# A change to a kernel

A Trainium2 kernel in raw Bass. Each change is traced through the code before it is run; then its result is given, and at the end why.

## The inputs

From the reference program:

~~~python
kernel_name = 'mk_macaron_d4_jaxref_r8_d9d932'
~~~

The reference program's inputs, by name, type and shape:

~~~text
L0_attn_x: float32 [4, 512, 128]
L0_attn_qkv_w: float32 [384, 128]
L0_attn_qkv_b: float32 [384]
L0_attn_proj_w: float32 [128, 128]
L0_attn_proj_b: float32 [128]
L0_attn_rel_pos_emb: float32 [255, 128]
L0_ffn_gate_w: float32 [8, 128]
L0_ffn_w1: float32 [8, 128, 512]
L0_ffn_b1: float32 [8, 512]
L0_ffn_w2: float32 [8, 512, 128]
L0_ffn_b2: float32 [8, 128]
L1_attn_Wq1: float32 [64, 128]
L1_attn_Wk1: float32 [64, 128]
L1_attn_Wq2: float32 [128, 128]
L1_attn_Wk2: float32 [128, 128]
L1_attn_Wv: float32 [128, 128]
L1_attn_Wo: float32 [128, 128]
L1_attn_bo: float32 [128]
L1_ffn_gate_weight: float32 [8, 128]
L1_ffn_w_gate: float32 [8, 64, 128]
L1_ffn_w_up: float32 [8, 64, 128]
L1_ffn_w_down: float32 [8, 128, 64]
L1_ffn_ws_gate: float32 [128, 128]
L1_ffn_ws_up: float32 [128, 128]
L1_ffn_ws_down: float32 [128, 128]
L2_attn_W_in: float32 [128, 256]
L2_attn_b_in: float32 [256]
L2_attn_W_out: float32 [128, 128]
L2_attn_b_out: float32 [128]
L2_ffn_w_gate: float32 [8, 128]
L2_ffn_w_in: float32 [8, 512, 128]
L2_ffn_w_out: float32 [8, 128, 512]
L3_attn_ln_gamma: float32 [128]
L3_attn_ln_beta: float32 [128]
L3_attn_W_qkv: float32 [384, 128]
L3_attn_b_qkv: float32 [384]
L3_attn_W_out: float32 [128, 128]
L3_attn_b_out: float32 [128]
L3_ffn_wg: float32 [128, 8]
L3_ffn_w1: float32 [8, 128, 512]
L3_ffn_b1: float32 [8, 512]
L3_ffn_w2: float32 [8, 512, 128]
L3_ffn_b2: float32 [8, 128]
~~~

## The kernel

This version passes the check below. Parts that the changes do not touch are left out, as marked.

~~~python
from contextlib import ExitStack
import concourse.bass as bass
from concourse import mybir
# ... lines 4 to 9 stand in the diff
AX = mybir.AxisListType.X
P = 128
B, T, D = 4, 512, 128
TOKENS = B * T
TILES = TOKENS // P
GROUP = T // P
E = 8
HID = 512
CH = HID // P
HEADS, HD = 16, 8
EPS = 1e-5
CAP0 = -(-5 * TOKENS // (4 * E))
# ... lines 22 to 27 stand in the diff
        return g.spent[-1][1]
    return sem
def clear_semaphores(g, kept=()):
    g.nc.clear_and_free_semaphores([s for name, s in g.spent if name not in kept])
    g.nc.all_engine_barrier(sem_only=True)
    g.spent[:] = [(name, s) for name, s in g.spent if name in kept]
class LayerNormSems:
    def __init__(self, sem, twice=False, gate=None):
        self.stats, self.moments, self.var_eps = sem("ln_stats"), sem("ln_moments"), sem("ln_var_eps")
        self.rstd, self.xn = sem("ln_rstd"), sem("ln_rows")
        self.xnt_psum, self.xnt = sem("ln_rows_transposed"), sem("ln_columns")
        self.twice = twice
        self.gate = gate
        if gate is not None:
            self.logits_psum, self.logits = sem("ln_logits_psum"), sem("ln_logits")
        if twice:
            self.outer = LayerNormSems(lambda n: sem("outer_" + n))
            self.summed = sem("ln_summed")
# ... lines 46 to 52 left out
def ln_moments(g, v, s, b):
# ... lines 54 to 58 left out
    nc.vector.tensor_scalar(g.var_eps[:, GROUP * b:GROUP * (b + 1)],
                            g.moments[:, GROUP * b:GROUP * (b + 1), 1],
                            EPS, None, ALU.add).then_inc(s.var_eps, 1)
# ... lines 62 to 66 left out
def ln_rows(g, v, s, b, src=None):
    src = g.x if src is None else src
    v.wait_ge(s.rstd, b + 1)
    for i in range(GROUP * b, GROUP * (b + 1)):
        g.nc.vector.tensor_scalar(g.xn[:, i, 0:D], src[:, i, 0:D], g.moments[:, i, 0:1],
                                  g.rstd[:, i:i + 1], ALU.subtract, ALU.mult).then_inc(s.xn, 1)
def ln_outer(g, v, s, b):
    ln_rows(g, v, s.outer, b)
    v.wait_ge(s.outer.xn, GROUP * (b + 1))
    tiles = slice(GROUP * b, GROUP * (b + 1))
    g.nc.vector.tensor_tensor(g.x[:, tiles, :], g.x[:, tiles, :], g.xn[:, tiles, 0:D], ALU.add).then_inc(s.summed, 1)
# ... lines 78 to 81 left out
def ln_transpose(g, pe, s, b, bank, one_bank=False):
    pe.wait_ge(s.xn, GROUP * (b + 1))
    if one_bank and b >= 1:
        pe.wait_ge(s.xnt if s.gate is None else s.logits, b)
    for j in range(GROUP):
        mm = g.nc.tensor.transpose(bank[:, j * P:(j + 1) * P], g.xn[:, GROUP * b + j, 0:D], g.ident[:])
    mm.then_inc(s.xnt_psum, 1)
def ln_columns(g, act, s, b, bank):
    act.wait_ge(s.xnt_psum, b + 1)
    dst = g.xnt[:, b * T:(b + 1) * T]
# ... lines 92 to 102 left out
        mm = g.nc.tensor.matmul(bank[:, j * E:(j + 1) * E], g.xnt[:, i * P:(i + 1) * P], s.gate, start=True, stop=True)
# ... lines 104 to 122 left out
def write_untaken(g, queue, mixtures):
    for n in mixtures:
        rows = g.dispatched[n]
        queue.dma_start(rows.rearrange("(p j) d -> p j d", p=P),
                        g.untaken[:, None, :].to_broadcast([P, rows.shape[0] // P, D + 1])).then_inc(g.untaken_written[n], 16)
def zero_returned(g, queue, half):
    rows = g.returned[half * TOKENS:(half + 1) * TOKENS, :]
    queue.dma_start(rows.rearrange("(p j) d -> p j d", p=P),
                    g.untaken[:, None, 0:D].to_broadcast([P, TILES, D])).then_inc(g.returned_zeroed, 16)
def setup(g, beside):
    nc = g.nc
    with ExitStack() as ctx:
        sem = semaphores(g, "setup")
        loaded = [sem(f"x_loaded{b}") for b in range(B)]
        small_loaded, made, ident_made, masked = sem("small_loaded"), sem("made"), sem("ident_made"), sem("masks")
        ln = LayerNormSems(sem, gate=g.gates[:, 0, :])
        block = ctx.enter_context(nc.Block(no_gpsimd_drain=True))
        @block.sync
        def _(sp):
# ... lines 142 to 146 left out
            beside.load(sp)
# ... lines 148 to 150 left out
            zero_returned(g, sp, 0)
            sp.wait_ge(small_loaded, 16 * 5)
        @block.tensor
        def _(pe):
# ... lines 155 to 168 stand in the diff
            nc.vector.memset(g.neg_half[:], -0.5)
            nc.vector.memset(g.untaken[:], 0.0).then_inc(made, 1)
            v.wait_ge(made, 1)
            nc.vector.memset(g.untaken[:, D:D + 1], OUT_OF_BOUNDS).then_inc(made, 1)
            for e in range(E):
                nc.vector.memset(g.rev[:, :, e], float(E - e))
            beside.fill_lines(v)
# ... lines 176 to 183 left out
        def _(pool):
            n = [0]
            def after(ins):
                n[0] += 1
                ins.then_inc(masked, 1)
                pool.wait_ge(masked, n[0])
            nc.gpsimd.memset(g.ident[:], 0.0).then_inc(ident_made, 1)
            pool.wait_ge(ident_made, 1)
            nc.gpsimd.affine_select(out=g.ident[:], in_=g.ident[:], compare_op=ALU.not_equal, fill=1.0,
                                    base=0, pattern=[[-1, P]], channel_multiplier=1).then_inc(ident_made, 1)
            pool.wait_ge(ident_made, 2)
# ... lines 195 to 208 stand in the diff
                after(nc.gpsimd.affine_select(out=chunks, in_=chunks, compare_op=ALU.not_equal, fill=1.0,
                                              base=-part * E, pattern=[[-2, E // 2], [-1, 2], [0, P // 2]], channel_multiplier=1))
            after(nc.gpsimd.memset(g.mask_kq[:], 0.0))
            after(nc.gpsimd.affine_select(out=g.mask_kq[:], in_=g.mask_kq[:], compare_op=ALU.is_ge, fill=MASKED,
                                          base=0, pattern=[[1, P]], channel_multiplier=-1))
            after(nc.gpsimd.memset(g.mask_qk[:], 0.0))
            after(nc.gpsimd.affine_select(out=g.mask_qk[:], in_=g.mask_qk[:], compare_op=ALU.is_ge, fill=MASKED,
                                          base=0, pattern=[[-1, P]], channel_multiplier=1))
# ... lines 217 to 220 left out
    v, tiles = g.nc.vector, scores.shape[1]
# ... lines 222 to 231 left out
class Routing:
    CHOOSE, PLACE = 5, 7
    def __init__(self, g, ctx, name, n, choices, cap):
        sem = semaphores(g, name)
        sb = lambda n, shape, dt=F32: ctx.enter_context(g.nc.sbuf_tensor(f"{name}_{n}", shape, dt))
        self.g, self.choices, self.cap = g, choices, cap
        self.slots, self.dispatched, self.untaken_written = E * cap, g.dispatched[n], g.untaken_written[n]
        self.step, self.chosen, self.counted, self.taken, self.slots_ready, self.scattered = (sem(n) for n in (
            "routing_step", "chosen", "ranks_counted", "ranks_taken", "slots", "scattered"))
        self.steps = 0
        picks = choices * TILES
        self.best, self.tie = sb("best", [P, choices, TILES]), sb("expert_from_last", [P, choices, TILES])
        self.hot = sb("onehot", [P, choices, TILES, E], BF16)
        self.work, self.rest = sb("route_work", [P, GROUP, E]), sb("rest_logits", [P, GROUP, E])
        self.product = sb("rank_products", [P, TILES, E])
        self.base, self.rank, self.keep = sb("base", [P, picks]), sb("rank", [P, picks]), sb("keep", [P, picks])
        self.slot, self.scatter_i = sb("slot", [P, picks]), sb("scatter_i", [P, picks], U32)
# ... lines 249 to 327 left out
    def scatter(self, pool, c, first, tiles, rows):
# ... lines 329 to 331 left out
        for k in range(first, first + tiles):
            at = c * TILES + k
# ... lines 334 to 338 left out
def moe_capacity(g, name, routing, routed, w1, b1, w2, b2, last=False, twice=False, gate=None, beside=None, prefetch=None,
# ... lines 340 to 342 left out
    full, rest = cap // P, cap % P
# ... lines 344 to 347 left out
    with ExitStack() as ctx:
        sem = semaphores(g, name)
        sb = lambda n, shape, dt=F32: ctx.enter_context(nc.sbuf_tensor(f"{name}_{n}", shape, dt))
# ... lines 351 to 386 left out
        def _(sp):
# ... lines 388 to 416 left out
            for b in range(B):
                for c in range(choices):
                    at = c * TILES + GROUP * b
# ... lines 420 to 473 left out
        def _(act):
# ... lines 475 to 478 left out
            if choices == 2:
                nc.scalar.copy(xn2[:, :, 0:D], g.xn[:, :, 0:D])
                nc.scalar.copy(xn2[:, :, D], g.token[:, TILES:2 * TILES]).then_inc(numbered, 1)
# ... lines 482 to 485 left out
            def copy_columns(e, i):
                act.wait_ge(dt_psum, e + 1)
                nc.scalar.copy(dt_sb[i][:], xnt_bank[i][:, 0:cap]).then_inc(dt_ready, 1)
            def hidden(e, i):
                for c in range(CH):
                    act.wait_ge(h_psum, CH * e + c + 1)
                    nc.scalar.activation(h_sb[i][:, c, :], h_bank[c][:, 0:cap], ACT.Relu,
                                         bias=b1_sb[:, bass.ds(e * CH + c, 1)]).then_inc(h_ready, 1)
# ... lines 494 to 498 left out
            hidden(E - 2, 0)
            copy_columns(E - 1, 1)
            hidden(E - 1, 1)
# ... lines 502 to 508 stand in the diff
        def _(v):
            n = [0]
            def after(ins):
                n[0] += 1
                ins.then_inc(route, 1)
                v.wait_ge(route, n[0])
            nc.vector.memset(g.spare[:], 0.0).then_inc(o_ready, 2)
            for b in to_route:
                routing.choose(v, 0, b)
# ... lines 518 to 522 left out
            if choices == 1:
                nc.vector.tensor_tensor(expd[:], logits[:], best[:, 0, :, None].to_broadcast([P, TILES, E]),
                                        ALU.subtract).then_inc(exp_in, 1)
# ... lines 526 to 528 left out
            else:
                nc.vector.tensor_tensor(expd[:, :, 0], best[:, 1, :], best[:, 0, :], ALU.subtract).then_inc(exp_in, 1)
# ... lines 531 to 537 left out
            for e in range(E):
# ... lines 539 to 549 left out
                nc.vector.tensor_tensor(o_sb[i][:, 0:full, :], o_bank[i][:, 0:full * D].rearrange("p (t d) -> p t d", d=D),
                                        b2_sb[:, e:e + 1, :].to_broadcast([P, full, D]), ALU.add).then_inc(o_ready, 1)
            def add_rows(b):
                v.wait_ge(returned[b], 16 * choices)
                for c in range(choices):
                    if c:
                        v.wait_ge(added, (choices * b + c) * GROUP)
                    for j in range(GROUP * b, GROUP * (b + 1)):
                        k = c * TILES + j
                        nc.vector.scalar_tensor_tensor(g.x[:, j, :], back[:, k, :], weight[:, k:k + 1],
                                                       g.x[:, j, :], ALU.mult, ALU.add).then_inc(added, 1)
# ... lines 561 to 595 left out
def ffn1(g, name, gate=None, prefetch=None, fill=()):
# ... lines 597 to 599 left out
    with ExitStack() as ctx:
        sem = semaphores(g, name)
        sb = lambda n, shape, dt=F32: ctx.enter_context(nc.sbuf_tensor(f"{name}_{n}", shape, dt))
# ... lines 603 to 605 left out
        weights_ready, turned, columns_ready = sem("combine_ready"), sem("combine_turned"), sem("combine_columns")
# ... lines 607 to 624 left out
        units = [(b, c) for b in range(B) for c in range(chunks)]
# ... lines 626 to 714 left out
            def after(ins):
                n[0] += 1
                ins.then_inc(route, 1)
                v.wait_ge(route, n[0])
# ... lines 719 to 773 left out
    def __init__(self, g, ctx, name, products):
        sem = semaphores(g, name)
        self.g, self.products = g, products
        self.loaded = [sem(f"loaded{i}") for i in range(2)]
        self.product, self.copied = sem("product"), sem("copied")
        self.w_in = ctx.enter_context(g.nc.sbuf_tensor(f"{name}_in", [P, 2, 4 * CH, D], F32))
        self.w_out = ctx.enter_context(g.nc.sbuf_tensor(f"{name}_out", [P, 2, 4 * CH, D], F32))
# ... lines 781 to 794 left out
    def copy(self, act, banks):
        for i in range(2):
            act.wait_ge(self.product, i + 1)
            self.g.nc.scalar.copy(self.products[:, i, :], banks[i][:]).then_inc(self.copied, 1)
def ffn2(g, name, products, gate=None, prefetch=None):
# ... lines 800 to 802 left out
        sb = lambda n, shape, dt=F32: ctx.enter_context(nc.sbuf_tensor(f"{name}_{n}", shape, dt))
# ... lines 804 to 817 left out
        units = [(b, u) for b in range(B) for u in order]
# ... lines 819 to 877 left out
            def after(ins):
                n[0] += 1
                ins.then_inc(route, 1)
                v.wait_ge(route, n[0])
# ... lines 882 to 935 left out
class RecurrenceWeights:
    def __init__(self, g, ctx):
        sb = lambda n, shape: ctx.enter_context(g.nc.sbuf_tensor(f"rec2_{n}", shape, F32))
        self.g, self.loaded = g, semaphores(g, "rec2")("weights_loaded")
        self.win, self.wout = sb("win", [P, 2 * D]), sb("wout", [P, D])
        self.bin, self.bout = sb("bin", [P, 2]), sb("bout", [P, D])
    def load(self, sp):
        a = self.g.a
        for dst, src in ((self.win, a["l2_win"]), (self.wout, a["l2_wout"]), (self.bin, a["l2_bin"]),
                         (self.bout, a["l2_bout"].partition_broadcast(P))):
            sp.dma_start(dst[:], src).then_inc(self.loaded, 16)
def recurrence2(g, name, weights, gate):
    nc, a = g.nc, g.a
    with ExitStack() as ctx:
        sem = semaphores(g, name)
        sb = lambda n, shape, dt=F32: ctx.enter_context(nc.sbuf_tensor(f"{name}_{n}", shape, dt))
# ... lines 952 to 993 left out
        def _(act):
            for b in range(B):
# ... lines 996 to 1000 left out
                nc.scalar.activation(sh[:, b % 2, :], hid_bank[b % 2][:], ACT.Sigmoid, bias=bin_sb[:, 1:2]).then_inc(sig, 1)
# ... lines 1002 to 1010 left out
        def _(v):
            n = [0]
            def after(ins):
                n[0] += 1
                ins.then_inc(step, 1)
                v.wait_ge(step, n[0])
            def add(b):
                v.wait_ge(y_psum, b + 1)
                rows = g.x[:, GROUP * b:GROUP * (b + 1), :]
# ... lines 1020 to 1022 left out
                nc.vector.tensor_tensor(rows, rows, out[:].rearrange("p (t d) -> p t d", d=D), ALU.add).then_inc(added, 1)
# ... lines 1024 to 1026 left out
            for b in range(B):
# ... lines 1028 to 1030 left out
                nc.vector.scalar_tensor_tensor(drive[:, b % 2, :], silu[:, b % 2, :], 0.1, sg[:, b % 2, :],
                                               ALU.mult, ALU.mult).then_inc(used, 1)
# ... lines 1033 to 1035 left out
                nc.vector.tensor_tensor_scan(states[:, b % 2, :], decay[:], drive[:, b % 2, :], 0.0,
                                             ALU.mult, ALU.add).then_inc(scanned, 1)
# ... lines 1038 to 1048 left out
GROUPS = 4
GH = HEADS // GROUPS
NG = B * GROUPS
RING = 4
# ... lines 1053 to 1058 stand in the diff
R1, R2 = 4, 8
KR = R1 * R2
MAX_AT1 = 3 * KR
K_ROWS1 = MAX_AT1 + MAX_PARTS
GROUP_ROWS = P // GROUPS
def slots():
# ... lines 1065 to 1076 stand in the diff
            "turned", "lined", "lines_stored", "tiled"))
# ... lines 1078 to 1085 stand in the diff
            sp.dma_start(self.tables[:, k, :], src).then_inc(self.loaded, 16)
    def fill_lines(self, v):
# ... lines 1088 to 1098 stand in the diff
                                ).then_inc(self.summed, 1)
        v.wait_ge(self.summed, 1)
# ... lines 1101 to 1130 stand in the diff
                      ).then_inc(self.tiled, 16)
class AttentionWeights:
    def __init__(self, g, ctx, kind):
        sb = lambda n, shape: ctx.enter_context(g.nc.sbuf_tensor(f"att{kind}_{n}", shape, F32))
        self.g, self.layer, self.projected_apart = g, f"l{kind}", kind != 1
        self.loaded = semaphores(g, f"att{kind}")("weights_loaded")
        self.wo, self.bo = sb("wo", [P, D]), sb("bo", [P, D])
        if self.projected_apart:
            self.wq, self.wk, self.wv = sb("wq", [P, P]), sb("wk", [P, P]), sb("wv", [P, P])
            self.bq, self.bk, self.bv = sb("bq", [P, 1]), sb("bk", [P, 1]), sb("bv", [P, D])
            self.loads = 16 * 8
        else:
            self.wqk = sb("wqk", [P, T])
            self.loads = 16 * 3
    def load(self, sp):
        part = lambda n: self.g.a[f"{self.layer}_{n}"]
# ... lines 1147 to 1151 left out
        for dst, src in pairs + [(self.wo, part("wo")), (self.bo, part("bo").partition_broadcast(P))]:
            sp.dma_start(dst[:], src).then_inc(self.loaded, 16)
def attention(g, name, kind, weights, gate, bias=None, routing=None):
    nc, a = g.nc, g.a
    causal = kind != 3
    split = kind != 1
    scale = HD ** -0.5 if split else KR ** -0.5
    first_query = [P * s if causal else 0 for s in range(GROUP)]
    width = [T - f for f in first_query]
    keys_seen = [P * (i + 1) if causal else T for i in range(GROUP)]
    units = [[0], [1, 3], [2]] if causal else [[0], [1], [2], [3]]
    row_units = [[3], [2, 0], [1]] if causal else [[0], [1], [2], [3]]
    offset, unit_at, at = {}, [], 0
    for u in units:
        unit_at.append(at)
        for s in u:
            offset[s], at = at, at + width[s]
    prob_width, U = at, len(units)
# ... lines 1170 to 1181 stand in the diff
        proj, taken, hi_ready, rem_ready, mid_ready, parts_ready = (sem(n) for n in (
            "projected", "projections_taken", "high_parts", "remainders", "middle_parts", "parts"))
        v_psum, v_ready = sem("values_psum"), sem("values")
        written, first_written = sem("terms_written"), sem("first_terms_written")
# ... lines 1186 to 1189 left out
        cols_psum, probs_ready = sem("columns_pass"), sem("probs")
# ... lines 1191 to 1203 left out
        columns = sb("columns", [P, T])
        if split:
            wq, wk, wv, bq, bk, bv = weights.wq, weights.wk, weights.wv, weights.bq, weights.bk, weights.bv
            bq_scaled, q_scaled = sb("bq_scaled", [P, 1]), sem("query_bias_scaled")
            rest = sb("qk", [P, 2, T])
            parts = sb("parts", [P, 2, PARTS, T], BF16)
            q_op, k_op = sb("queries", [P, RING, PAIRS, T], BF16), sb("keys", [P, RING, PAIRS, T], BF16)
            op_loads, max_loads = 4, 8
        else:
# ... lines 1213 to 1215 left out
            rest = sb("rest", [P, 2, 2, T])
            parts = sb("parts", [P, 2, 2, PARTS, T], BF16)
# ... lines 1218 to 1221 left out
        rows_bank = lambda k: 2 * (k % 2)
        cols_bank = 4
        o_bank, misc_bank = g.bank[6], g.bank[7]
        block = ctx.enter_context(nc.Block(no_gpsimd_drain=True))
# ... lines 1226 to 1241 left out
        def _(sp):
            def write_side(b, side, rows, done):
                dst = g.terms[b % 2][side]
# ... lines 1245 to 1272 left out
            def load_operands(G):
# ... lines 1274 to 1288 left out
                else:
                    sp.wait_ge(written, 32 * (G + 1))
                    stored = [g.terms[G % 2][side].rearrange("k (r j) t -> (k r) j t", j=GH) for side in range(2)]
                    part = lambda side, k: stored[side][KR * k:KR * (k + 1)]
                    sp.dma_start(q_op[0:KR, i, 0, :, :], part(0, 0)).then_inc(op_loaded[i], 16)
                    sp.dma_start(q_op[KR:3 * KR, i, 0, :, :], stored[0][0:2 * KR]).then_inc(op_loaded[i], 16)
                    sp.dma_start(q_op[0:3 * KR, i, 1, :, :], stored[0][0:3 * KR]).then_inc(op_loaded[i], 16)
                    sp.dma_start(k_op[0:KR, i, 0, :, :], part(1, 2)).then_inc(op_loaded[i], 16)
                    sp.dma_start(k_op[KR:3 * KR, i, 0, :, :], stored[1][KR:3 * KR]).then_inc(op_loaded[i], 16)
                    sp.dma_start(k_op[0:3 * KR, i, 1, :, :], stored[1][0:3 * KR]).then_inc(op_loaded[i], 16)
            def load_maxima(G):
                sp.wait_ge(max_turned, G + 1)
                i = G % RING
                for quarter in range(4):
                    queries = lambda rows: rows.rearrange("k p (t a c) -> k p t a c", t=GROUP, a=4)[:, :, :, quarter, :]
                    if split:
                        for r in range(2):
                            at = 32 * quarter + GH * r
                            sp.dma_start(queries(q_op[HALF * r + MAX_AT:HALF * r + K_ROWS, i, :, :]),
                                         max_t[at:at + GH, G % 2, :]).then_inc(max_loaded[G % 2], 16)
                    else:
                        at = 32 * quarter
                        sp.dma_start(queries(q_op[MAX_AT1:K_ROWS1, i, 1, :, :]),
                                     max_t[at:at + MAX_PARTS * GH, G % 2, :]).then_inc(max_loaded[G % 2], 16)
# ... lines 1313 to 1324 left out
        def _(pe):
# ... lines 1326 to 1330 left out
            def rows_unit(G, p, u):
# ... lines 1332 to 1334 left out
                c0 = 0
                for t in row_units[u]:
                    query, w = slice(t * P, (t + 1) * P), keys_seen[t]
                    for r in range(2):
                        dst = g.psum[:, rows_bank(k) + r, c0:c0 + w]
                        if split:
                            half = slice(HALF * r, HALF * r + MAX_AT)
                            mm = nc.tensor.matmul(dst, q_op[half, i, p, query], k_op[half, i, p, 0:w],
                                                  start=c0 == 0, stop=kind == 3, skip_group_check=True)
                        else:
                            j = 2 * p + r
                            nc.tensor.matmul(dst, q_op[0:3 * KR, i, 0, j, query], k_op[0:3 * KR, i, 0, j, 0:w],
                                             start=c0 == 0, stop=False, skip_group_check=True)
                    c0 += w
                if kind == 3:
                    mm.then_inc(rows_psum, 1)
            def rows_bias(G, p, u):
                k, c0 = G * X + p * U + u, 0
# ... lines 1353 to 1365 stand in the diff
                i, k, j = G % RING, 2 * (G * X + p * U + u) + r, 2 * p + r
                if k >= 2:
                    pe.wait_ge(probs_ready, k - 1)
                c0 = 0
                for s in units[u]:
                    dst = g.psum[:, cols_bank + r, c0:c0 + width[s]]
                    key, query = slice(s * P, (s + 1) * P), slice(first_query[s], T)
                    if split:
                        half = slice(HALF * r, HALF * r + K_ROWS)
                        mm = nc.tensor.matmul(dst, k_op[half, i, p, key], q_op[half, i, p, query],
                                              start=c0 == 0, stop=kind == 3, skip_group_check=True)
                    else:
                        nc.tensor.matmul(dst, k_op[0:3 * KR, i, 0, j, key], q_op[0:3 * KR, i, 0, j, query],
                                         start=c0 == 0, stop=False, skip_group_check=True)
                        nc.tensor.matmul(dst, k_op[0:K_ROWS1, i, 1, j, key], q_op[0:K_ROWS1, i, 1, j, query],
                                         start=False, stop=False, skip_group_check=True)
# ... lines 1382 to 1398 stand in the diff
                b = G // GROUPS
                if s == 0:
                    pe.wait_ge(probs_ready, 2 * X * (G + 1))
# ... lines 1402 to 1404 left out
                for j in range(GH):
                    mm = nc.tensor.matmul(o_bank[VW * j:VW * (j + 1), first_query[s]:T],
                                          values[:, b % 2, s, GH * (G % GROUPS) + j, :],
# ... lines 1408 to 1440 left out
            def first_projections():
                pe.wait_ge(loaded, weights.loads)
# ... lines 1443 to 1451 left out
            def first_tiles():
                pe.wait_ge(loaded, weights.loads)
# ... lines 1454 to 1466 left out
            def split_turn(n, b, q, turn):
# ... lines 1468 to 1491 left out
            def outer_turn(n, b, q, turn):
# ... lines 1493 to 1518 left out
            for n, b, q in slots():
                C, R = 0 <= n < NG, 0 <= n + 2 < NG
# ... lines 1521 to 1526 left out
                for x in range(X):
                    p, u = divmod(x, U)
                    if R:
                        rows_unit(n + 2, p, u)
                    if C:
                        if x == 0:
                            pe.wait_ge(max_loaded[n % 2], 16 * max_loads * (n // 2 + 1))
                        for r in range(2):
# ... lines 1535 to 1549 stand in the diff
                p, u = divmod(x, U)
                w = sum(width[s] for s in units[u])
                for r in range(2):
                    act.wait_ge(cols_psum, 2 * (G * X + x) + r + 1)
                    if G >= 2 and x == 0 and r == 0:
                        act.wait_ge(o_psum, G - 1)
                    nc.scalar.activation(probs[:, G % 2, 2 * p + r, unit_at[u]:unit_at[u] + w],
                                         g.psum[:, cols_bank + r, 0:w], ACT.Exp).then_inc(probs_ready, 1)
            def copy_context(G):
# ... lines 1559 to 1561 left out
                nc.scalar.copy(context_t[:], o_bank[:]).then_inc(o_copied, 1)
            def copy_columns(b):
# ... lines 1564 to 1566 left out
                nc.scalar.copy(columns[:], misc_bank[:]).then_inc(c_ready, 1)
            def first_parts():
                for side in range(2):
                    act.wait_ge(taken, side + 1)
                    nc.scalar.copy(parts[:, side, 0, :], rest[:, side, :]).then_inc(hi_ready, 1)
                for side in range(2):
                    act.wait_ge(rem_ready, side + 1)
                    nc.scalar.copy(parts[:, side, 1, :], rest[:, side, :]).then_inc(mid_ready, 1)
# ... lines 1575 to 1580 left out
            def take_tile(b, t):
# ... lines 1582 to 1588 left out
                nc.scalar.copy(pj[:, b % 2, t, HEADS * R1:T], bank[:, HEADS * R1:T]).then_inc(taken, 1)
            def take_outer(G, side, bank):
# ... lines 1591 to 1593 left out
                nc.scalar.copy(rest[:, G % 2, side, :], bank[:]).then_inc(outer_taken, 1)
            def middle_outer(G, side):
                act.wait_ge(rem_ready, 2 * G + side + 1)
                nc.scalar.copy(parts[:, G % 2, side, 1, :], rest[:, G % 2, side, :]).then_inc(mid_ready, 1)
            def split_turn(n, b, q, turn):
# ... lines 1599 to 1614 left out
            def outer_turn(n, b, q, turn):
# ... lines 1616 to 1659 left out
        def _(v):
            steps, max_steps = [0], [0]
            def after(ins):
                steps[0] += 1
                ins.then_inc(norm_step, 1)
                v.wait_ge(norm_step, steps[0])
            def row_maxima(G, x):
                p, u = divmod(x, U)
                k, c0 = G * X + x, 0
# ... lines 1669 to 1675 left out
            def split_maxima(G):
# ... lines 1677 to 1679 left out
                if split:
                    best = maxima[:, G % 2, :, :].rearrange("q t (p r) -> q t p r", r=2)
                    part = lambda k: max_parts[:, :, 0:2 * GH].rearrange("q t (r k p) -> q k t p r", r=2, k=MAX_PARTS)[:, k]
# ... lines 1683 to 1812 left out
        def _(pool):
# ... lines 1814 to 1842 left out
            def add_bias(b):
                rows = g.x[:, GROUP * b:GROUP * (b + 1), :]
# ... lines 1845 to 1892 left out
class Shared:
    def __init__(self, nc, a, out):
        sb = lambda n, shape, dt=F32: nc.alloc_sbuf_tensor(n, shape, dt)
        self.nc = nc
        self.a, self.out = a, out
        self.spent = []
        self.x = sb("x_rows", [P, TILES, D])
        self.xn = sb("normalised_rows", [P, TILES, D + 1])
        self.xnt = sb("normalised_columns", [P, TOKENS])
        self.gates = sb("gates", [P, 4, E])
        self.logits = sb("logits", [P, TILES, E])
        self.gamma_beta = sb("gamma_beta", [P, 2])
        self.untaken = sb("untaken", [P, D + 1])
        self.token_i = sb("token_numbers_i", [P, 2 * TILES], U32)
        self.token = sb("token_numbers", [P, 2 * TILES])
        self.expert_selector = sb("expert_selector", [P, E // 2, P], BF16)
        self.stats = sb("stats", [P, TILES, 6])
        self.moments = sb("moments", [P, TILES, 2])
        self.var_eps = sb("var_eps", [P, TILES])
# ... lines 1912 to 1918 stand in the diff
        self.mask_kq = sb("mask_kq", [P, P], BF16)
        self.mask_qk = sb("mask_qk", [P, P], BF16)
        self.rev = sb("rev", [P, TILES, E])
        self.tie = sb("tie", [P, TILES])
        self.spare = sb("spare", [P, 1])
        self.psum = nc.alloc_psum_tensor("psum", [P, 8, T], F32)
# ... lines 1925 to 1931 stand in the diff
        self.untaken_written = [nc.alloc_semaphore(f"untaken_written{n}") for n in range(4)]
        self.returned_zeroed = nc.alloc_semaphore("returned_zeroed")
def program(nc, a, out, wanted=range(12)):
    g = Shared(nc, a, out)
    gate = [g.gates[:, layer, :] for layer in range(4)]
    route = lambda ctx, n, name, choices, cap: Routing(g, ctx, name, n, choices, cap)
    mixture = lambda name, layer, routing, routed, **more: moe_capacity(
        g, name, routing, routed, a[layer + "_w1"], a[layer + "_b1"], a[layer + "_w2"], a[layer + "_b2"], **more)
    with nc.sbuf_tensor("products2", [P, 2, 4 * D], F32) as products:
        with ExitStack() as routes:
# ... lines 1942 to 1955 stand in the diff
        with ExitStack() as ctx:
            weights = AttentionWeights(g, ctx, 1)
            ffn1(g, "ffn1_0", prefetch=weights)
            attention(g, "att1", 1, weights, gate[1])
        ffn1(g, "ffn1_1", gate[2], fill=(2, 3))
        clear_semaphores(g)
        with ExitStack() as ctx:
            weights = RecurrenceWeights(g, ctx)
            ffn2(g, "ffn2_0", products, prefetch=weights)
# ... lines 1965 to 1967 left out
    with ExitStack() as routes:
        first, second = route(routes, 2, "route3_0", 2, CAP3), route(routes, 3, "route3_1", 2, CAP3)
        with ExitStack() as ctx:
            weights = AttentionWeights(g, ctx, 3)
# ... lines 1972 to 1989 left out
    for layer, w, bias, wo, bo in (("l0", "L0_attn_qkv_w", "L0_attn_qkv_b", "L0_attn_proj_w", "L0_attn_proj_b"),
                                   ("l3", "L3_attn_W_qkv", "L3_attn_b_qkv", "L3_attn_W_out", "L3_attn_b_out")):
# ... lines 1992 to 2024 left out
~~~

## The check

Each version is built for the chip and then run in the instruction-level simulator with its race detector on. The run must end, and the outputs must be finite and agree with the reference within bounds. A version can fail by a data race, a semaphore race, a deadlock, NaN or inf, wrong values, a read of memory that it has not written, or a refusal by the build. The simulator fills memory that was never written with NaN and refuses most reads of bytes that still belong to an earlier tile.

## Change 1, to the kernel above

~~~diff
--- before.py
+++ after.py
@@ -4,6 +4,7 @@
 from concourse.bass import IndirectOffsetOnAxis
 F32 = mybir.dt.float32
 BF16 = mybir.dt.bfloat16
+F16 = mybir.dt.float16
 U32 = mybir.dt.uint32
 ALU = mybir.AluOpType
 ACT = mybir.ActivationFunctionType
@@ -22,6 +23,7 @@
 CAP3 = 2 * -(-TOKENS // E)
 OUT_OF_BOUNDS = 1.0e6
 MASKED = -1.0e30
+F16_LEAST = -65504.0
 def semaphores(g, name):
     def sem(n):
         g.spent.append((name, g.nc.alloc_semaphore(f"{name}_{n}")))
@@ -155,14 +157,14 @@
             pe.wait_ge(ident_made, 2)
             pe.wait_ge(small_loaded, 16 * 5)
             ln_transpose_and_logits(g, pe, ln, range(B), lambda b: g.bank[b])
-            pe.wait_ge(masked, 1)
+            pe.wait_ge(masked, 2)
             beside.turn(pe, g.bank[B])
         @block.scalar
         def _(act):
             ln_columns_and_logits(g, act, ln, range(B), lambda b: g.bank[b])
             beside.copy_lines(act, g.bank[B])
             beside.store_lines(act)
-            act.wait_ge(masked, 7)
+            act.wait_ge(masked, 6)
             nc.scalar.copy(g.xn[:, :, D], g.token[:, 0:TILES])
         @block.vector
         def _(v):
@@ -195,14 +197,16 @@
             for b in range(B):
                 ln_rstd(g, pool, ln, b)
             after(nc.gpsimd.tensor_copy(g.identb[:], g.ident[:]))
-            after(nc.gpsimd.memset(g.flipb[:], 0.0))
-            after(nc.gpsimd.affine_select(out=g.flipb[:], in_=g.flipb[:], compare_op=ALU.not_equal, fill=1.0,
-                                          base=1 - P, pattern=[[1, P]], channel_multiplier=1))
+            after(nc.gpsimd.tensor_copy(beside.identh[:], g.ident[:]))
             after(nc.gpsimd.memset(g.onesb[:], 1.0))
             after(nc.gpsimd.affine_select(out=g.beforeb[:], in_=g.onesb[:], compare_op=ALU.is_ge, fill=0.0,
                                           base=-1, pattern=[[1, P]], channel_multiplier=-1))
             after(nc.gpsimd.iota(g.token_i[:], pattern=[[P, 2 * TILES]], base=0, channel_multiplier=1))
             after(nc.gpsimd.tensor_copy(g.token[:], g.token_i[:]))
+            after(nc.gpsimd.memset(beside.flips[:], 0.0))
+            for part, unit in enumerate((RelativeBias.UNIT, 1.0)):
+                after(nc.gpsimd.affine_select(out=beside.flips[:, part, :], in_=beside.flips[:, part, :], compare_op=ALU.not_equal,
+                                              fill=unit, base=1 - P, pattern=[[1, P]], channel_multiplier=1))
             after(nc.gpsimd.memset(g.expert_selector[:], 0.0))
             chunks = g.expert_selector[:].rearrange("p c (h r) -> p c h r", h=2)
             for part in range(PARTS):
@@ -502,7 +506,7 @@
             if products:
                 products.copy(act, xnt_bank)
             if beside:
-                act.wait_ge(beside.tiled, 16 * (PARTS + 1))
+                act.wait_ge(beside.tiled, 16 * (BIAS_PARTS + 1))
             if not last:
                 ln_columns_and_logits(g, act, ln, range(B), lambda b: g.bank[2 + b])
         @block.vector
@@ -1053,6 +1057,7 @@
 VW = 32
 PARTS, TERMS = 3, 6
 MAX_PARTS = 2
+BIAS_PARTS = 2
 HALF = 64
 MAX_AT = TERMS * HD
 K_ROWS = MAX_AT + MAX_PARTS
@@ -1065,12 +1070,13 @@
     return [(n, n // GROUPS, n % GROUPS) for n in range(-2 * GROUPS + 1, NG + GROUPS)]
 class RelativeBias:
     L = 3 * P
-    LO, MID, HI, BACK = 0, 1, 2, 4
-    ROWS = 5 * HEADS
-    def __init__(self, g, ctx, name, kq, qk):
+    HI, LO, BACK = 0, 1, 2
+    ROWS = 3 * HEADS
+    UNIT = 256.0
+    def __init__(self, g, ctx, name, kq, qk, flips):
         sem = semaphores(g, name)
         sb = lambda n, shape, dt=F32: ctx.enter_context(g.nc.sbuf_tensor(f"{name}_{n}", shape, dt))
-        self.g, self.kq, self.qk = g, kq, qk
+        self.g, self.kq, self.qk, self.flips = g, kq, qk, flips
         self.loaded, self.summed, self.less_last, self.split, self.lines_filled = (sem(n) for n in (
             "loaded", "summed", "less_last", "split", "lines_filled"))
         self.turned, self.lined, self.stored, self.tiled = (sem(n) for n in (
@@ -1078,8 +1084,9 @@
         self.tables = sb("tables", [P, 3, P])
         self.sums = sb("sums", [P, 3, HEADS])
         self.rest = sb("rest", [P, HEADS])
-        self.parts = sb("parts", [P, 5, HEADS], BF16)
-        self.line = sb("line", [self.ROWS, self.L], BF16)
+        self.parts = sb("parts", [P, 3, HEADS], F16)
+        self.line = sb("line", [self.ROWS, self.L], F16)
+        self.identh = sb("identh", [P, P], F16)
     def load(self, sp):
         a = self.g.a
         for k, src in enumerate((a["l0_rel"], a["l0_rel_back"], a["l0_rel"][P - 1, :].partition_broadcast(P))):
@@ -1088,11 +1095,10 @@
         nc, line = self.g.nc, self.line
         nc.vector.memset(line[:], 0.0).then_inc(self.lines_filled, 1)
         v.wait_ge(self.lines_filled, 1)
-        nc.vector.memset(line[self.HI * HEADS:(self.HI + 1) * HEADS, 0:P], MASKED).then_inc(self.lines_filled, 1)
-        nc.vector.memset(line[self.BACK * HEADS:(self.BACK + 1) * HEADS, 2 * P:self.L], MASKED).then_inc(self.lines_filled, 1)
+        nc.vector.memset(line[self.HI * HEADS:(self.HI + 1) * HEADS, 0:P], F16_LEAST).then_inc(self.lines_filled, 1)
+        nc.vector.memset(line[self.BACK * HEADS:(self.BACK + 1) * HEADS, 2 * P:self.L], F16_LEAST).then_inc(self.lines_filled, 1)
     def sum_heads(self, v):
         nc, parts = self.g.nc, self.parts
-        nc.vector.memset(parts[:], 0.0).then_inc(self.split, 1)
         v.wait_ge(self.loaded, 48)
         nc.vector.tensor_reduce(self.sums[:].rearrange("p k h -> p (k h)"),
                                 self.tables[:].rearrange("p k (h d) -> p (k h) d", d=HD), axis=AX, op=ALU.add
@@ -1101,30 +1107,28 @@
         nc.vector.tensor_tensor(self.sums[:, 0:2, :], self.sums[:, 0:2, :],
                                 self.sums[:, 2:3, :].to_broadcast([P, 2, HEADS]), ALU.subtract).then_inc(self.less_last, 1)
         v.wait_ge(self.less_last, 1)
+        nc.vector.tensor_scalar(parts[:, self.HI:self.BACK + 1:self.BACK - self.HI, :], self.sums[:, 0:2, :],
+                                1.0 / self.UNIT, None, ALU.mult).then_inc(self.split, 1)
         v.wait_ge(self.split, 1)
-        nc.vector.tensor_copy(parts[:, self.HI:self.BACK + 1:self.BACK - self.HI, :], self.sums[:, 0:2, :]
-                              ).then_inc(self.split, 1)
+        nc.vector.scalar_tensor_tensor(self.rest[:], parts[:, self.HI, :], -self.UNIT, self.sums[:, 0, :],
+                                       ALU.mult, ALU.add).then_inc(self.split, 1)
         v.wait_ge(self.split, 2)
-        nc.vector.tensor_tensor(self.rest[:], self.sums[:, 0, :], parts[:, self.HI, :], ALU.subtract).then_inc(self.split, 1)
-        v.wait_ge(self.split, 3)
-        nc.vector.tensor_copy(parts[:, self.MID, :], self.rest[:]).then_inc(self.split, 1)
-        v.wait_ge(self.split, 4)
-        nc.vector.tensor_tensor(parts[:, self.LO, :], self.rest[:], parts[:, self.MID, :], ALU.subtract).then_inc(self.split, 1)
+        nc.vector.tensor_copy(parts[:, self.LO, :], self.rest[:]).then_inc(self.split, 1)
     def turn(self, pe, bank):
-        pe.wait_ge(self.split, 5)
-        self.g.nc.tensor.transpose(bank.bitcast(BF16)[0:self.ROWS, 0:P], self.parts[:].rearrange("p k h -> p (k h)"),
-                                   self.g.identb[:]).then_inc(self.turned, 1)
+        pe.wait_ge(self.split, 3)
+        self.g.nc.tensor.transpose(bank.bitcast(F16)[0:self.ROWS, 0:P], self.parts[:].rearrange("p k h -> p (k h)"),
+                                   self.identh[:]).then_inc(self.turned, 1)
     def copy_lines(self, act, bank):
         act.wait_ge(self.lines_filled, 3)
         act.wait_ge(self.turned, 1)
-        self.g.nc.scalar.copy(self.line[:, P:2 * P], bank.bitcast(BF16)[0:self.ROWS, 0:P]).then_inc(self.lined, 1)
+        self.g.nc.scalar.copy(self.line[:, P:2 * P], bank.bitcast(F16)[0:self.ROWS, 0:P]).then_inc(self.lined, 1)
     def store_lines(self, act):
         act.wait_ge(self.lined, 1)
         act.dma_start(self.g.bias_lines, self.line[:]).then_inc(self.stored, 16)
     def load_tiles(self, act):
         act.wait_ge(self.stored, 16)
         lines = self.g.bias_lines.tensor
-        for n in range(PARTS):
+        for n in range(BIAS_PARTS):
             act.dma_start(self.kq[:, :, n, :], bass.AP(lines, n * HEADS * self.L + 1, [[1, P], [self.L, HEADS], [1, 2 * P]])
                           ).then_inc(self.tiled, 16)
         act.dma_start(self.qk[:], bass.AP(lines, self.BACK * HEADS * self.L, [[1, P], [self.L, HEADS], [1, 2 * P]])
@@ -1170,12 +1174,12 @@
     PAIRS = GH // 2
     X = PAIRS * U
     context_at = {1: 0, 2: 1, 4: 2, 5: 3} if causal else {1: 0, 3: 1, 5: 2, 7: 3}
-    turn_at = {x: x for x in range(6)} if causal else {0: 0, 1: 1, 2: 2, 4: 3, 5: 4, 6: 5}
+    turn_at = {x: x for x in range(6)} if causal else {0: 0, 1: 1, 2: 2, 3: 3, 4: 4, 6: 5}
     with ExitStack() as ctx:
         sem = semaphores(g, name)
         sb = lambda n, shape, dt=F32: ctx.enter_context(nc.sbuf_tensor(f"{name}_{n}", shape, dt))
         if kind == 0:
-            bias_kq, bias_qk = bias
+            bias_kq, bias_qk, flips = bias
         ln = LayerNormSems(sem, gate=gate)
         loaded, wo, bo = weights.loaded, weights.wo, weights.bo
         ones_placed, values_zeroed = sem("ones_placed"), sem("values_zeroed")
@@ -1353,13 +1357,18 @@
                 for t in row_units[u]:
                     w = keys_seen[t]
                     near = min(2 * P, w) if kind == 0 else P
-                    for r in range(2):
-                        dst = g.psum[:, rows_bank(k) + r, c0 + w - near:c0 + w]
-                        if kind == 0:
-                            h = GH * (G % GROUPS) + 2 * p + r
-                            mm = nc.tensor.matmul(dst, g.flipb[:], bias_qk[:, h, 2 * P - near:2 * P], start=False, stop=True, skip_group_check=True)
-                        else:
-                            mm = nc.tensor.matmul(dst, g.identb[:], g.mask_qk[:], start=False, stop=True, skip_group_check=True)
+                    dst = lambda r: g.psum[:, rows_bank(k) + r, c0 + w - near:c0 + w]
+                    if kind == 0:
+                        for turn in range(2):
+                            for r in range(2):
+                                h, half = GH * (G % GROUPS) + 2 * p + r, HALF * ((turn + r) % 2)
+                                mm = nc.tensor.matmul(dst(r), flips[half:half + HALF, 0, :],
+                                                      bias_qk[half:half + HALF, h, 2 * P - near:2 * P],
+                                                      start=False, stop=turn == 1, skip_group_check=True)
+                    else:
+                        for r in range(2):
+                            mm = nc.tensor.matmul(dst(r), g.identb[:], g.mask_qk[:], start=False, stop=True,
+                                                  skip_group_check=True)
                     c0 += w
                 mm.then_inc(rows_psum, 1)
             def columns_unit(G, p, u, r):
@@ -1382,17 +1391,26 @@
                     c0 += width[s]
                 if kind == 3:
                     mm.then_inc(cols_psum, 1)
-            def columns_bias(G, p, u, r):
+            def columns_bias(G, p, u):
                 c0 = 0
                 for s in units[u]:
-                    if kind == 0:
-                        w, h = min(2 * P, width[s]), GH * (G % GROUPS) + 2 * p + r
-                        for n in range(PARTS):
-                            mm = nc.tensor.matmul(g.psum[:, cols_bank + r, c0:c0 + w], g.flipb[:], bias_kq[:, h, n, 0:w],
-                                                  start=False, stop=n == PARTS - 1, skip_group_check=True)
-                    else:
-                        mm = nc.tensor.matmul(g.psum[:, cols_bank + r, c0:c0 + P], g.identb[:], g.mask_kq[:],
-                                              start=False, stop=True, skip_group_check=True)
+                    w, last = min(2 * P, width[s]), s == units[u][-1]
+                    for n in range(BIAS_PARTS):
+                        for turn in range(2):
+                            for r in range(2):
+                                h, half = GH * (G % GROUPS) + 2 * p + r, HALF * ((turn + r) % 2)
+                                end = last and n == BIAS_PARTS - 1 and turn == 1
+                                mm = nc.tensor.matmul(g.psum[:, cols_bank + r, c0:c0 + w], flips[half:half + HALF, n, :],
+                                                      bias_kq[half:half + HALF, h, n, 0:w], start=False, stop=end,
+                                                      skip_group_check=True)
+                                if end:
+                                    mm.then_inc(cols_psum, 1)
+                    c0 += width[s]
+            def columns_mask(r, u):
+                c0 = 0
+                for s in units[u]:
+                    mm = nc.tensor.matmul(g.psum[:, cols_bank + r, c0:c0 + P], g.identb[:], g.mask_kq[:],
+                                          start=False, stop=True, skip_group_check=True)
                     c0 += width[s]
                 mm.then_inc(cols_psum, 1)
             def context_step(G, s):
@@ -1535,15 +1553,17 @@
                             columns_unit(n, p, u, r)
                     if R and causal:
                         rows_bias(n + 2, p, u)
-                    if C and causal:
+                    if C and kind == 0:
+                        columns_bias(n, p, u)
+                    if C and kind == 1:
                         for r in range(2):
-                            columns_bias(n, p, u, r)
+                            columns_mask(r, u)
+                    if x in turn_at:
+                        (split_turn if split else outer_turn)(n, b, q, turn_at[x])
                     if x in context_at and 0 <= n - 1 < NG:
                         if n == 1 and x == 1 and not split:
                             bank_free(other_last, o_copied, 1)
                         context_step(n - 1, context_at[x])
-                    if x in turn_at:
-                        (split_turn if split else outer_turn)(n, b, q, turn_at[x])
         @block.scalar
         def _(act):
             def exponentials(G, x):
@@ -1912,7 +1932,6 @@
         self.rstd = sb("rstd", [P, TILES])
         self.neg_half = sb("neg_half", [P, TILES])
         self.ident = sb("ident", [P, P])
-        self.flipb = sb("flipb", [P, P], BF16)
         self.identb = sb("identb", [P, P], BF16)
         self.onesb = sb("onesb", [P, P], BF16)
         self.beforeb = sb("beforeb", [P, P], BF16)
@@ -1925,7 +1944,7 @@
         self.bank = [self.psum[:, i, :] for i in range(8)]
         self.terms = [[nc.dram_tensor(f"score_terms{i}_{side}", (TERMS, P, T), BF16).ap() for side in range(2)]
                       for i in range(2)]
-        self.bias_lines = nc.dram_tensor("bias_lines", (RelativeBias.ROWS, RelativeBias.L), BF16).ap()
+        self.bias_lines = nc.dram_tensor("bias_lines", (RelativeBias.ROWS, RelativeBias.L), F16).ap()
         self.dispatched = [nc.dram_tensor(f"dispatched{n}", (slots, D + 1), F32).ap()
                            for n, slots in enumerate((E * CAP0, E * CAP0, E * CAP3, E * CAP3))]
         self.returned = nc.dram_tensor("returned", (2 * TOKENS, D), F32).ap()
@@ -1942,14 +1961,15 @@
             first, second = route(routes, 0, "route0_0", 1, CAP0), route(routes, 1, "route0_1", 1, CAP0)
             with ExitStack() as ctx:
                 weights = AttentionWeights(g, ctx, 0)
-                bias_kq = ctx.enter_context(nc.sbuf_tensor("bias_kq", [P, HEADS, 3, 2 * P], BF16))
-                bias_qk = ctx.enter_context(nc.sbuf_tensor("bias_qk", [P, HEADS, 2 * P], BF16))
+                bias_kq = ctx.enter_context(nc.sbuf_tensor("bias_kq", [P, HEADS, BIAS_PARTS, 2 * P], F16))
+                bias_qk = ctx.enter_context(nc.sbuf_tensor("bias_qk", [P, HEADS, 2 * P], F16))
+                flips = ctx.enter_context(nc.sbuf_tensor("flips", [P, 2, P], F16))
                 with ExitStack() as beside:
-                    bias = RelativeBias(g, beside, "bias", bias_kq, bias_qk)
+                    bias = RelativeBias(g, beside, "bias", bias_kq, bias_qk, flips)
                     setup(g, bias)
                     mixture("moe0_0", "l0", first, 0, beside=bias, prefetch=weights)
                 clear_semaphores(g, ("att0", "route0_1"))
-                attention(g, "att0", 0, weights, gate[0], (bias_kq, bias_qk), routing=second)
+                attention(g, "att0", 0, weights, gate[0], (bias_kq, bias_qk, flips), routing=second)
             with ExitStack() as ctx:
                 mixture("moe0_1", "l0", second, B - 1, gate=gate[1], products=ExpertProducts(g, ctx, "products2", products))
         clear_semaphores(g)
~~~

### Trace

**1. The hunks in order.**
- F16 and `F16_LEAST` are added.
- Setup: the PE's wait on `masked` goes 1→2; Act's goes 7→6.
- Pool: the `g.flipb` memset and select go. A copy into `beside.identh` and three instructions on `beside.flips` come in.
- MoE Act: `tiled` target uses `BIAS_PARTS` = 2.
- `RelativeBias`: rows are now HI, LO, BACK (48 rows), fp16 tiles, `UNIT` = 256, a new `identh`; the memset of `parts` goes and `split` ends at 3.
- `attention`: kind 3's `turn_at` moves; `rows_bias` and `columns_bias` work in 64-row halves; `columns_mask` is split off; turns precede context steps.
- Allocations: `flipb` dropped, `flips` added, `bias_kq` smaller, `bias_lines` fp16.

**2. Counts on `masked`.** `after` increments once each: identb 1, identh 2, onesb 3, beforeb 4, iota 5, token 6. The PE reads `identh` after 2, and Act reads `g.token` after 6. Both match. Then flips take 7, 8, 9. Every step also waits on its own count, so the select over `flips[:, part, :]` follows its memset. The remaining lines of the vector block (176 to 183) are left out; no printed wait there names `masked`.

**3. Is every byte of `parts` written now that the memset is gone?** `0:3:2` writes parts 0 and 2 from `sums[:, 0:2, :]`, shapes [P, 2, 16] both. `parts[:, self.LO, :]` is part 1. All 48 columns are covered. The `split` values: tensor_scalar 1, scalar_tensor_tensor 2, copy 3. Vector waits at 1 before reading HI and at 2 before reading `rest`; the PE waits for 3. The removed `split` increment by the memset has no waiter left. The tensor_scalar follows `less_last` ≥ 1, so the same-engine read of `sums` is covered.

**4. Arithmetic.** HI = fp16(sum/256), rest = sum − 256·HI, LO = fp16(rest). The matmul restores 256·HI with `flips[:, 0]` and 1·LO with `flips[:, 1]`; `load_tiles` puts row group n into `kq[:, :, n]`, n = 0 HI, n = 1 LO, and the loop uses `flips[half..., n, :]`. BACK is also scaled by 1/256 and `rows_bias` uses part 0. Consistent. For a sum of 0.05, HI is about 2e-4, a normal fp16; the remainder is near 2e-5, where fp16's spacing is about 6e-8, so the pair is precise. BACK alone has relative error 2^-11, better than one bf16 part. The Trainium skill does not say whether the PE flushes fp16 subnormals; that stays a small doubt.

**5. Could the smaller mask overflow or fail to mask?** −65504 is finite in fp16; times 256 it is about −1.68e7 in fp32 PSUM. Exp of that is zero. The other products in the column are 0 times a finite number, so no NaN. LO's row keeps zero over 0:P from the first memset, so the mask enters once.

**6. Line rows and DMAs.** The memsets start at partitions 0 and 32, legal starts. `lines_filled` reaches 3, as `copy_lines` wants. The transpose is fp16 in, fp16 out, identity fp16: [128, 48] to [48, 128]. Highest kq column: 1 + 127 + 255 = 383, inside L = 384. BACK is rows 32 to 47 of 48. DMAs: two kq and one qk, 48 in all; the wait is 16·3 = 48. The DMA is fp16 to fp16, so HWDGE needs no cast.

**7. Do two halves give the whole flip?** Half 0 (partitions 0–63) gives outputs m = 127 − p in 64..127 and adds zero to the others; half 64 gives m in 0..63. With `start=False` both add where the bits were set by `rows_unit` or `columns_unit`, which cover the whole width. For r = 0 halves are 0 then 64; for r = 1, 64 then 0. Complete for both.

**8. Different row tiles now write one bank without a semaphore. Can they collide?** The Trainium skill's PSUM page warns that two row tiles writing one bank at once raise an error. First trip, rows, banks A and B: M1 (tile 0, A), M2 (tile 64, B), M3 (tile 64, A), M4 (tile 0, B). M3 needs tile 64, so it follows M2's streaming; M1 started before M2 with the same width. M4 starts after M3, so after M2, the last writer of B. The tensor page states that matmuls start and end in program order.

Next trip, n = 1 or the next s: M5 (tile 0, A) queues behind M4 on tile 0, and M3 ended before M4. M6 (tile 64, B) starts after M5, hence after M4. With the unit [1, 3], widths 256 then 128, the same holds, as both r share a width. Entering: `columns_unit` r = 0 wrote bank 4 from tile 0 and r = 1 bank 5 from tile 64, which agrees with turn 0. The alternation keeps one bank to one tile at a time, by a narrow margin rather than by a wait.

**9. Increments.** `end` holds at the last s, n = 1, turn = 1: once for r = 0, then once for r = 1. Exponentials wait for 2(G·X + x) + r + 1, the same order. At the r = 0 increment all writes to bank 4 are earlier. For rows, `mm` is the last r = 1 matmul; bank A's M3 precedes it, and completion is in order. `stop` is missing on the earlier s pieces; kind 1's masks already leave unstopped columns that are read, and on trn2 `last_mm` has no effect. Could `mm` be stale in `columns_mask`? It is assigned in each s.

**10. Turns before context steps.** The PE now runs turn x before context at x, for all kinds. A turn that waited for the same slot's context copy would hang. Turn bodies, `bank_free` and the order on Act, Vector and Pool are left out. `context_step` waits for `probs_ready` of G = n − 1, produced from earlier slots. At n = 1, x = 1 with kind 1, turn 1 now precedes `bank_free(other_last, o_copied, 1)`. What turn 1 takes cannot be read here. For kind 3, turns 3 and 4 move from x = 4, 5 to 3, 4; contexts are at 3, 5, 7. No printed line shows a cycle.

**11. Lifetimes and names.** `flips` is written by Pool in setup and lives in the outer `ctx` until after `attention`; the setup block and the barrier in `clear_semaphores` precede the reads. `identh` is read only by `turn`, inside the stack of `beside`. `g.flipb` has no printed reader left. Kinds 1 and 3 never reach `flips`. `bias_kq` falls from 24576 to 16384 bytes, so space shrinks.

**12. Weighing.** Bias numbers, counts and shapes agree. The riskiest new access is the write to one bank from both row tiles, closed by the `HALF * ((turn + r) % 2)` alternation with in-order matmuls; next is the unseen turn order in step 10. Forecast: it passes, with a remaining chance of a bank conflict report or a deadlock.

Verdict before the run: it passes the check (chance of passing: 79 in 100).

### Result

The version failed with a data race.

~~~text
PsumBankConflict: PSUM bank conflict (core 0): PE WRITE(psum) and the earlier PE WRITE(psum) both use PSUM bank 0, partitions 0-31, and nothing orders them: the earlier instruction is PE instruction #250 and engine PE is only synchronized with PE instructions through #243. PSUM collision: two Tensor Engine matmuls from different row tiles (stationary operands at SBUF partitions 0 and 64, tiling mode 64x128) write the same PSUM bank quadrant (partitions 0-127 and 0-127) without ordering. The PE array runs different row tiles of one tiling mode concurrently; on trn2 this is NRT error 1004 (PSUM_COLLISION) at 4 or more fp32 columns per matmul and silently wrong sums at 1-2 columns.
Prior Instruction I-1479 :  PE Matmult out=[dt.float32@psum_set+256:[[4096, 128], [1, 256]]] in=[dt.float16@bias_qk_set:[[4096, 64], [1, 256]], dt.float16@flips_set:[[256, 64], [1, 128]]] start_tensor_calc=False stop_tensor_calc=False tile_size=(64, 128) tile_position=(0, 0) 
Current Instruction I-1481 :  PE Matmult out=[dt.float32@psum_set+256:[[4096, 128], [1, 256]]] in=[dt.float16@bias_qk_set+262144:[[4096, 64], [1, 256]], dt.float16@flips_set+16384:[[256, 64], [1, 128]]] start_tensor_calc=False stop_tensor_calc=True tile_size=(64, 128) tile_position=(64, 0) 
~~~

## Trying a fix

Step 8 raised this collision but dismissed it wrongly. The earlier write, I-1479 (#250), is `rows_bias` at r = 0, turn = 0: `row_units[0]` is [3], so `dst(0)` is bank 0 from column 256, and `half` is 0. I-1481 is r = 0, turn = 1: the same columns with `half` 64. Only I-1480, for r = 1, stands between, and PE is synchronised only through #243. Queue order with an alternation does not order row tiles. The loops over `turn` brought this in; `columns_bias` repeats it. A repair can have each bank's bias come from one row tile, or put a completed wait or an explicit drain between halves. A 128-row contraction sums both halves in one matmul, as the passing version did, and needs no semaphore; fp16 and the two parts remain.

~~~diff
--- before.py
+++ after.py
@@ -1360,10 +1360,8 @@
                     dst = lambda r: g.psum[:, rows_bank(k) + r, c0 + w - near:c0 + w]
                     if kind == 0:
-                        for turn in range(2):
-                            for r in range(2):
-                                h, half = GH * (G % GROUPS) + 2 * p + r, HALF * ((turn + r) % 2)
-                                mm = nc.tensor.matmul(dst(r), flips[half:half + HALF, 0, :],
-                                                      bias_qk[half:half + HALF, h, 2 * P - near:2 * P],
-                                                      start=False, stop=turn == 1, skip_group_check=True)
+                        for r in range(2):
+                            h = GH * (G % GROUPS) + 2 * p + r
+                            mm = nc.tensor.matmul(dst(r), flips[:, 0, :], bias_qk[:, h, 2 * P - near:2 * P],
+                                                  start=False, stop=True, skip_group_check=True)
                     else:
                         for r in range(2):
@@ -1397,13 +1395,12 @@
                     w, last = min(2 * P, width[s]), s == units[u][-1]
                     for n in range(BIAS_PARTS):
-                        for turn in range(2):
-                            for r in range(2):
-                                h, half = GH * (G % GROUPS) + 2 * p + r, HALF * ((turn + r) % 2)
-                                end = last and n == BIAS_PARTS - 1 and turn == 1
-                                mm = nc.tensor.matmul(g.psum[:, cols_bank + r, c0:c0 + w], flips[half:half + HALF, n, :],
-                                                      bias_kq[half:half + HALF, h, n, 0:w], start=False, stop=end,
-                                                      skip_group_check=True)
-                                if end:
-                                    mm.then_inc(cols_psum, 1)
+                        for r in range(2):
+                            h = GH * (G % GROUPS) + 2 * p + r
+                            end = last and n == BIAS_PARTS - 1
+                            mm = nc.tensor.matmul(g.psum[:, cols_bank + r, c0:c0 + w], flips[:, n, :],
+                                                  bias_kq[:, h, n, 0:w], start=False, stop=end,
+                                                  skip_group_check=True)
+                            if end:
+                                mm.then_inc(cols_psum, 1)
                     c0 += width[s]
             def columns_mask(r, u):
~~~

Each bias matmul now reads all 128 partitions, so no bank receives bias halves from two row tiles. The change between 64-row score matmuls and 128-row bias matmuls already stood in the passing version. `cols_psum` still rises once for each r, in that order, and `rows_psum` once per unit; no space changes. The remaining risk is what the first fault hid: the unseen turn bodies now run before context steps, and the fp16 values have not yet been compared. Chance of passing: 85 in 100.

The patched version passed the check.

The run confirms that the race is gone and that the values and the reordered turns pass, though not on a chip. The patch gives up the split of the bias into half-height pieces, and keeps fp16, `BIAS_PARTS` and the turn order. The `columns_bias` hunk was not tested alone.

## Why change 1 failed

The deciding rule is in the Trainium skill's PSUM page: matmuls from different row tiles may not write one PSUM bank at the same time, and software must order them. Issue order on the PE does not count as that order. Before the change each bias matmul took `g.flipb[:]` on all 128 rows, so no bank received its bias from two row tiles and no wait between halves was needed.

On a chip the hazard between row tiles is measured at such widths, but whether these two overlap with the intervening matmul is not settled.

The trace in hindsight. Step 8 went wrong. It stood on the right lines, cited the rule, numbered the pair as M1 and M3, and then closed it: "The alternation keeps one bank to one tile at a time, by a narrow margin rather than by a wait." The page it drew on says matmuls start and end in program order, but an ordered start does not mean that M1 has finished when M3 begins; the same page has different row tiles running concurrently, with starts a few nanoseconds apart. That M3 can start only after M1's last write was an estimate from M2's width. The claims that "M3 ended before M4" and that M4 comes safely after M2 on bank B fail in the same way, since they too take an ordered start for a finished write. The PSUM page asks for software synchronisation between row tiles, and the printed loop has no `wait_ge` between turns.

Step 12 then called this closed by the very expression that causes the fault. The counts in steps 2, 3, 6 and 11 hold. The order of turns that step 10 could not settle is kept in the patched version, which passed. Step 10 lists kind 3's contexts as 3, 5, 7 and leaves out the one at x = 1, which has no bearing on this fault.

To carry over. When matmuls of one tiling mode write the same quadrants of one PSUM bank, whether or not they accumulate, list the row tile of each; if two differ, demand a wait for the earlier one's completion or an explicit drain between them, or give each row tile its own bank, or bring the matmuls to one row tile or one 128-row contraction, because the PE's program order and equal widths are no substitute.
